# A change to a kernel

A Trainium2 kernel in raw Bass. Each change is traced through the code before it is run; then its result is given, and at the end why.

## The inputs

The reference program's inputs, by name, type and shape:

~~~text
x: float32 [16, 128, 256]
ctx_2048: float32 [16, 128, 256]
mask_BxSxS2_ff0: float32 [16, 128, 128]
g_xattn: float32 [4]
g_ffn: float32 [4]
L0_xattn_Wq: float32 [512, 256]
L0_xattn_Wk: float32 [256, 64]
L0_xattn_Wv: float32 [256, 64]
L0_xattn_Wsk: float32 [256, 64]
L0_xattn_Wsv: float32 [256, 64]
L0_xattn_Wo: float32 [256, 256]
L0_ffn_router_w: float32 [8, 256]
L0_ffn_w1: float32 [8, 256, 128]
L0_ffn_w2: float32 [8, 256, 128]
L0_ffn_w3: float32 [8, 128, 256]
L1_xattn_gamma: float32 []
L1_ffn_gate_w: float32 [8, 256]
L1_ffn_expert_w: float32 [8, 256, 256]
L1_ffn_expert_b: float32 [8, 256]
L2_xattn_wq: float32 [256, 256]
L2_xattn_bq: float32 [256]
L2_xattn_wk: float32 [256, 256]
L2_xattn_bk: float32 [256]
L2_xattn_wv: float32 [256, 256]
L2_xattn_bv: float32 [256]
L2_xattn_wo: float32 [256, 256]
L2_xattn_bo: float32 [256]
L2_ffn_factors: float32 [8, 256, 256]
L2_ffn_bias: float32 [256]
L3_ffn_w12: float32 [8, 256, 256]
L3_ffn_w3: float32 [8, 256, 128]
L3_ffn_router_w: float32 [8, 256]
L3_ffn_expert_bias: float32 [8]
L3_ffn_sw1: float32 [1024, 256]
L3_ffn_sw2: float32 [1024, 256]
L3_ffn_sw3: float32 [256, 1024]
~~~

## The kernel

This version passes the check below. Parts that the changes do not touch are left out, as marked.

~~~python
import numpy as np
from contextlib import ExitStack
import concourse.bass as bass
from concourse import mybir
F32 = mybir.dt.float32
BF16 = mybir.dt.bfloat16
F32R = mybir.dt.float32r
U32 = mybir.dt.uint32
ALU = mybir.AluOpType
ACT = mybir.ActivationFunctionType
AX = mybir.AxisListType
NB = 16
T = 128
C = 256
NC = C // 128
# ... lines 16 to 27 left out
TOP_E = 8
class Flag:
    def __init__(self, sem, per, credit=0, base=0):
        self.sem, self.per, self.credit = sem, per, base + credit
        self.given = credit
    def at(self, item, k):
        return item * self.per + (k + self.credit)
def bass_program(nc, a, out, n_stages=8):
    ctx = ExitStack()
    with ctx:
        def sb(name, shape, dt=F32):
            return ctx.enter_context(nc.sbuf_tensor(name, shape, dt))
        def sem(name):
            return ctx.enter_context(nc.semaphore(name))
        def flag(name, per, credit=0):
            return Flag(sem(name), per, credit)
        def here():
            return (nc.sbuf_base + 31) // 32 * 32
        psum = ctx.enter_context(nc.psum_tensor("psum", [128, 8 * 512], F32))
        def bank(n, k=1):
            return psum[:, 512 * n:512 * (n + k)]
# ... lines 49 to 51 left out
        gates = sb("gates", [128, 9])
# ... lines 53 to 57 left out
        stats = sb("stats", [128, 4, 6])
        mv = sb("mv", [128, 4, 2])
# ... lines 60 to 63 left out
        xnT = sb("xnT", [128, 2, NC, 2 * T])
        zero_ready = sem("zero_ready")
        waited = sem("waited")
        early = here()
        w_attn = sb("w_attn", [128, 2560])
# ... lines 69 to 74 stand in the diff
        kT0 = sb("kT0", [128, HK0 // 2, 2, T], BF16)
        PT = sb("PT", [128, 12 * 512])
# ... lines 77 to 82 stand in the diff
        k_r = sb("k_r", [128, 128])
# ... lines 84 to 92 left out
        arena_at = here()
        arena = sb("arena", [128, 10240 + 3904])
        tail = arena[:, 10240:]
        v0 = arena[:, 10240:14080].rearrange("p (s c w) -> p s c w", s=2, c=3)
        w1a = arena[:, 0:4096].rearrange("p (e c v m) -> p e c v m", e=TOP_E, c=NC, v=2)
        w1b = arena[:, 4096:6144].rearrange("p (e n) -> p e n", e=TOP_E)
        w3e = arena[:, 6144:10240].rearrange("p (c n) -> p c n", c=NC)
# ... lines 100 to 106 left out
        ebias_at = here()
# ... lines 108 to 128 left out
        sil = sb("sil", [128, 2, 2 * T])
        hT = sb("hT", [128, 2, 2 * T])
# ... lines 131 to 146 left out
        cnat = sb("cnat", [128, 2, C])
        cparts_at = here()
        cparts = sb("cparts", [128, 2, 3, C], BF16)
        cres = sb("cres", [128, C])
        wkT = w_attn[:, 0:1024].rearrange("p (c g m) -> p c g m", c=NC, g=4)
# ... lines 152 to 154 left out
        rows4_at = here()
# ... lines 156 to 181 left out
        qoT = sb("qoT", [128, NC, T], BF16)
        def over(at, name, shape, dt=F32):
            return nc.alloc_sbuf_tensor_at(name, shape, dt, offset=at)
# ... lines 185 to 192 stand in the diff
        parts_at = here()
        W7C = W7 // NB
        w7_raw = over(parts_at, "w7_raw", [128, 2, W7C])
        with nc.sbuf_tensor("q_parts", [128, 2, H0, R0], BF16) as q_parts:
# ... lines 197 to 203 left out
        escr = nc.dram_tensor("escr", (3, TOP_E * C), BF16, kind="Internal").ap()
# ... lines 205 to 210 stand in the diff
        shared = {}
        def stage_flags(s, names, n_items=NB):
            for n, per, credit in names:
                count = NB // 2 if n[-1] in "01" else NB if (n, per, credit) in LN else n_items
                if (n, credit) not in shared:
                    shared[n, credit] = [sem(n + (f"_{credit}" if credit else "")), 0]
                entry = shared[n, credit]
                f[s, n] = Flag(entry[0], per, credit, entry[1])
                entry[1] += per * count
# ... lines 220 to 226 left out
        LN = [("stats", 1, 0), ("mv", 1, 0), ("veps", 1, 0), ("rstd", 1, 0), ("xn", 1, 0)]
        stage_flags(0, [
            ("ctx_loaded0", 16, 0), ("ctx_loaded1", 16, 0),
            ("stats", 1, 0), ("mv", 1, 0), ("veps", 1, 0), ("rstd", 1, 0), ("xn", 1, 0), ("xnT_psum", 1, 0), ("xnT", 1, 0),
            ("qkv_psum", 1, 0), ("qkv", 2, 0), ("parts", 8, 0), ("kT_psum", 1, 0), ("qT_psum", 2, 0), ("qkT", 3, 0),
            ("sq", 6, 0), ("mx", 6, 0), ("mparts", 4, 0), ("mxT_psum", 1, 0), ("mxT", 1, 0),
# ... lines 233 to 246 stand in the diff
        ff_flags(1)
        stage_flags(2, LN + [("parts", 5, 0), ("q_stored0", 16, 0), ("q_stored1", 16, 0), ("q_loaded0", 96, 0), ("q_loaded1", 96, 0),
# ... lines 249 to 252 left out
        stage_flags(4, LN + [("ctx_loaded0", 16, 0), ("ctx_loaded1", 16, 0), ("msk_loaded0", 32, 0), ("msk_loaded1", 32, 0), ("msk", 2, 0), ("quant", 6, 0), ("xT_psum", 1, 0), ("xT", 1, 0), ("q_psum", 1, 0), ("k_psum", 1, 0),
                             ("qdve", 3, 0), ("k", 4, 0), ("qT_psum", 1, 0), ("qT", 1, 0), ("sq", 2, 0), ("mx", 2, 0), ("mparts", 4, 0),
# ... lines 255 to 261 stand in the diff
            fl = f[s, "acc"]
# ... lines 263 to 266 left out
        def items(eng, front, back, n=NB, unroll=2):
            front(0, 0, 0)
            with eng.Fori(0, n // unroll - 1) as i:
                for u in range(unroll):
                    back(i * unroll + u, u % 2, lambda v=u: front(i * unroll + (v + 1), (v + 1) % 2, i + (v + 1) // 2))
            for b in range(n - unroll, n):
                nxt = (lambda v=b: front(v + 1, (v + 1) % 2, (v + 1) // 2)) if b + 1 < n else (lambda: None)
                back(b, b % 2, nxt)
        def plain(eng):
            eng.sem_inc(waited, 1)
        def s0_sp_first(sp):
            for b in range(2):
                sp.dma_start(ctxT[:, b], a["ctxT"][:, b]).then_inc(f[0, f"ctx_loaded{b}"].sem, 16)
        def s0_sp(sp):
            F = lambda n: f[0, n]
            def load(b, s):
                sp.dma_start(ctxT[:, s], a["ctxT"][:, b]).then_inc(F(f"ctx_loaded{s}").sem, 16)
# ... lines 284 to 287 left out
        def ln_stats(s, dve, b, slot, i4):
            F = lambda n: f[s, n]
            nc.vector.bn_stats(stats[:, i4], x[:, b]).then_inc(F("stats").sem, 1)
            dve.wait_ge(F("stats").sem, F("stats").at(b, 1))
            plain(dve)
            nc.vector.bn_aggr(mv[:, i4], stats[:, i4]).then_inc(F("mv").sem, 1)
# ... lines 294 to 300 left out
                pool.wait_ge(F("mv").sem, F("mv").at(b, 1))
# ... lines 302 to 312 left out
        def split3(V, eng, src, dst, res, fl, item, k0=0):
# ... lines 314 to 324 left out
        def pipeline(eng, first, body, last, ahead=1, n_items=NB):
            first()
            body(None, 0, ahead, 0, ahead // 2, 0)
            loops = (n_items - 1 - ahead) // 2
            with eng.Fori(0, loops) as i:
                for u in range(2):
                    body(i * 2 + u, i * 2 + (u + 1), i * 2 + (u + 1 + ahead), (u + 1) % 2, i + (1 + u + ahead) // 2, i + (1 + u) // 2)
            for b in range(2 * loops + 1, n_items):
                n = b + ahead if b + ahead < n_items else None
                body(b - 1, b, n, b % 2, n and n // 2, b // 2)
            last(n_items - 1, (n_items - 1) % 2)
# ... lines 336 to 382 left out
            def first():
                ln_stats(0, dve, 0, None, 0)
                ln_apply(0, dve, 0, 0, xn[:, 0, 0])
                split(0, 0)
                dve.wait_ge(loaded_x[1], 16)
# ... lines 388 to 406 left out
            def last(p, s):
                finish(p)
                update(p)
# ... lines 410 to 417 left out
                A.copy(xnT[:, s, :, 0:T], bank(0)[:, 0:C].rearrange("p (c t) -> p c t", c=NC)).then_inc(F("xnT").sem, 1)
# ... lines 419 to 422 left out
            def first():
                copy_xnT(0, 0)
                copy_qkv(0, 0)
# ... lines 426 to 442 left out
        def s0_pe(pe):
# ... lines 444 to 451 left out
                t.then_inc(F("xnT_psum").sem, 1)
# ... lines 453 to 555 left out
                    t.then_inc(F("st").sem, 1)
# ... lines 557 to 564 left out
            def first():
                transpose_xn(0, 0)
                project(0, 0, 0)
                pe.wait_ge(gates_ready, 3)
                pe.wait_ge(loaded_s0, 32)
            def last(p, s):
                values(p, s, (0, 1, 2, 3))
                spread(p)
                output(p)
# ... lines 574 to 596 left out
        def s4_weight_quant(dve, n):
            w, o = n // 2, n % 2
            k = 7 * n
            if n == 0:
                dve.wait_ge(w_loaded[4], 16)
            else:
                dve.wait_ge(wprep.sem, k)
            quant(dve, wq_n[:, w, o], qw[:, w, o], wsc[:, n].rearrange("p a b -> p (a b)"), qt_f[:], wprep, 0, k)
            nc.vector.tensor_scalar(diag[:, n], ident[:], wsc[:, n].rearrange("p a b -> p (a b)")[:, 1:2], None, ALU.mult).then_inc(wprep.sem, 1)
# ... lines 606 to 619 left out
        def s4_weights_pe(pe):
# ... lines 621 to 626 left out
# ... lines 627 to 634 stand in the diff
            F = lambda n: f[st, n]
            pe.wait_ge(F("xn").sem, F("xn").at(2 * p + 1, 1))
            for c in range(NC):
                for u in range(2):
                    t = nc.tensor.transpose(bank(0)[:, 256 * c + 128 * u:256 * c + 128 * (u + 1)], xn[:, s, u, 128 * c:128 * (c + 1)], ident[:])
            t.then_inc(F("xnT_psum").sem, 1)
        def ff_front_act(st, act, p, s):
# ... lines 642 to 648 stand in the diff
            pe.wait_ge(F("xnT").sem, F("xnT").at(p, 1))
            pe.wait_ge(F("lg").sem, F("lg").at(p, 0))
            for u in range(2):
                for c in range(NC):
# ... lines 653 to 657 left out
        ROUTE_STEPS = {1: 8, 3: 8, 7: 15}
        def router_step(st, dve, p, s, k):
# ... lines 660 to 675 left out
                dve.wait_ge(F("tanh").sem, F("tanh").at(p, 1))
# ... lines 677 to 693 left out
            elif name == "weights" and st != 7:
                dve.wait_ge(F("tanh").sem, F("tanh").at(p, 1))
# ... lines 696 to 707 left out
            elif name == "norm":
                t = V.scalar_tensor_tensor(wk[:], wk[:], gates[:, gate:gate + 1], bc(den[:], [128, 2, 2]), ALU.mult, ALU.mult)
            elif name == "spread":
                t = V.tensor_tensor(ohs[:], oh[:], bc(wk[:].unsqueeze(3), [128, 2, 2, TOP_E]), ALU.mult)
# ... lines 712 to 717 stand in the diff
            F = lambda n: f[st, n]
            if st == 7:
                act.wait_ge(F("lg").sem, F("lg").at(p, 1))
                nc.scalar.activation(th[:], lg[:], ACT.Tanh, scale=0.5).then_inc(F("tanh").sem, 1)
# ... lines 722 to 753 stand in the diff
                    pe.wait_ge(F("acc").sem, F("acc").at(b, 0))
# ... lines 755 to 794 stand in the diff
                for j in range(units):
# ... lines 796 to 829 stand in the diff
                if i > 0:
                    dve.wait_ge(acc.sem, acc.at(b, i))
                for u in range(2):
                    t = V.scalar_tensor_tensor(x[:, 2 * b + u], bank(4 + i % 2)[:, C * u:C * (u + 1)], cw[:, s, u, i:i + 1], x[:, 2 * b + u], ALU.mult, ALU.add)
# ... lines 834 to 868 stand in the diff
            def first():
# ... lines 870 to 881 stand in the diff
# ... lines 882 to 885 left out
            pipeline(pe, first, body, lambda p, s: None, n_items=NB // 2)
        def s3_act(act):
# ... lines 888 to 905 stand in the diff
                        for u in range(2):
                            k = 4 * j + 2 * e + u
                            if k >= 2:
# ... lines 909 to 917 stand in the diff
            def body(p, b, n, s, turn, turn_b):
                pe.wait_ge(F("xnT").sem, F("xnT").at(b, 1))
                if n is not None:
                    ff_front_pe(5, pe, n, 1 - s)
                pe.wait_ge(F("acc").sem, F("acc").at(b, -1))
                for u in range(2):
                    for c in range(NC):
                        t = nc.tensor.matmul(bank(2 + s)[:, C * u:C * (u + 1)], xnT[:, s, c, T * u:T * (u + 1)], fsum[:, c], start=(c == 0), stop=(c == NC - 1))
                t.then_inc(F("y").sem, 1)
# ... lines 927 to 931 left out
        def s5_dve(dve):
            F = lambda n: f[5, n]
            V = nc.vector
            def first():
                ff_front_dve(5, dve, 0, 0)
                ff_front_dve(5, dve, 1, 1)
            def body(p, b, n, s, turn, turn_b):
                xs = x[:, bass.ds(2 * b, 2)]
                V.tensor_tensor(xs, xs, fb[:].unsqueeze(1).to_broadcast([128, 2, C]), ALU.add).then_inc(F("bias").sem, 1)
                if n is not None:
                    dve.wait_ge(F("xnT_psum").sem, F("xnT_psum").at(b, 1))
# ... lines 943 to 945 left out
                V.scalar_tensor_tensor(xs, bank(2 + s).rearrange("p (u c) -> p u c", u=2), gs5[:], xs, ALU.mult, ALU.add).then_inc(F("acc").sem, 1)
# ... lines 947 to 975 left out
                    sp.wait_ge(F("st").sem, F("st").at(b, 4))
# ... lines 977 to 1029 left out
                V.scalar_tensor_tensor(q_tmp[64:128], bank(3)[64:128, C:2 * C], gg[64:128], bc_sb[64:128, 0:C], ALU.mult, ALU.mult).then_inc(F("on").sem, 1)
                wait("on", p, 1)
                V.tensor_tensor(x[:, p], x[:, p], q_tmp[:], ALU.add).then_inc(x_done.sem, 1)
            def first():
                for b in range(2):
                    ln_stats(2, dve, b, None, b)
                    operands(b, b)
# ... lines 1037 to 1052 left out
        def s2_act(act):
# ... lines 1054 to 1058 left out
            def body(p, b, n, s, turn, turn_b):
                if p is not None:
                    sums(p)
                for k in range(4):
                    act.wait_ge(F("st").sem, F("st").at(b, k + 1))
                    nc.scalar.activation(PT[:, 1024 * k:1024 * (k + 1)], bank(4 + 2 * (k % 2), 2), ACT.Exp, scale=0.25).then_inc(F("p").sem, 1)
            pipeline(act, lambda: act.wait_ge(v2_ready, 2), body, lambda p, s: sums(p), ahead=2)
        def s2_pe(pe):
# ... lines 1067 to 1086 left out
            def body(p, b, n, s, turn, turn_b):
# ... lines 1088 to 1121 left out
                    t.then_inc(F("st").sem, 1)
            def last(p, s):
                values(p, s, range(8))
                spread(p)
            pipeline(pe, lambda: None, body, last, ahead=2)
        def s4_sp(sp):
            F = lambda n: f[4, n]
            def load(b, s):
                sp.dma_start(ctxT[:, s], a["ctxT"][:, b]).then_inc(F(f"ctx_loaded{s}").sem, 16)
# ... lines 1131 to 1133 left out
            load(1, 1)
# ... lines 1135 to 1141 stand in the diff
            F = lambda n: f[4, n]
            P = nc.gpsimd
            rs = rstd_step(4, pool)
            def split(b, s, turn, wait=True):
                pool.wait_ge(F(f"msk_loaded{s}").sem, F(f"msk_loaded{s}").at(turn, 32))
                plain(pool)
                if wait:
                    pool.wait_ge(F("st").sem, F("st").at(b, -2))
# ... lines 1150 to 1152 left out
                P.tensor_tensor(mskp[:, s, :, 1], msk[:, s], mskp[:, s, :, 0].bitcast(F32), ALU.subtract).then_inc(F("msk").sem, 1)
# ... lines 1154 to 1161 left out
        def s4_dve(dve):
# ... lines 1163 to 1189 left out
                t.then_inc(F("on").sem, 1)
# ... lines 1191 to 1202 left out
            def first():
                ln_stats(4, dve, 0, None, 0)
                quantise(0, 0)
                scale(0, 0)
            def body(p, b, n, s, turn, turn_b):
# ... lines 1208 to 1224 left out
            def last(p, s):
                finish(p)
                update(p, None)
            pipeline(dve, first, body, last)
        def s4_act(act):
# ... lines 1230 to 1246 left out
            def first():
                copy_x(0)
                copy_k(0, 0)
                copy_q(0, 0)
# ... lines 1251 to 1253 left out
            def body(p, b, n, s, turn, turn_b):
# ... lines 1255 to 1268 left out
        def s4_pe(pe):
# ... lines 1270 to 1273 left out
            def transpose_x(b):
                wait("quant", b, 6)
                for c in range(2):
                    t = nc.tensor.transpose(bank(0).bitcast(BF16)[:, 128 * c:128 * (c + 1)], qx[:, 128 * c:128 * (c + 1)], identb[:])
# ... lines 1278 to 1293 stand in the diff
                for g in range(4):
# ... lines 1295 to 1324 left out
            def first():
                transpose_x(0)
                project(0, 0, 0)
                transpose_q(0)
            def body(p, b, n, s, turn, turn_b):
# ... lines 1330 to 1344 left out
                plain(pe)
                nc.tensor.transpose(bank(2).bitcast(BF16)[0:48, 0:128], mxp4[:].rearrange("p r h -> p (r h)"), identb[:]).then_inc(F("mxT_psum").sem, 1)
                for k in range(2):
# ... lines 1348 to 1353 stand in the diff
                            MM(bank(4 + r)[:, 128 * g:128 * (g + 1)], sel4[:, 4 * r + g], mxq4[:], start=False, stop=False, skip_group_check=True)
                    for g in range(4):
                        for r in (2 * k, 2 * k + 1):
                            t = MM(bank(4 + r)[:, 128 * g:128 * (g + 1)], kT4[32 * r:32 * r + 16, s, g], qT4[32 * r:32 * r + 16, s, g], start=False, stop=True, skip_group_check=True)
                    t.then_inc(F("st").sem, 1)
# ... lines 1359 to 1370 left out
            def last(p, s):
                values(p, s)
                transpose_values(p)
                transpose_o(p)
                output(p)
            pipeline(pe, first, body, last)
        def s6_sp(sp):
# ... lines 1378 to 1392 stand in the diff
                    load(i * 2 + (u + 2), u)
        sgm = PT[:, 5120:6144].rearrange("p (s n m) -> p s n m", s=2, n=2)
        def s6_dve(dve):
            F = lambda n: f[6, n]
            def norm(b, s):
                ln_stats(6, dve, b, None, s)
                ln_apply(6, dve, b, s, xn[:, s, 0])
            def first():
                norm(0, 0)
                norm(1, 1)
            def body(p, b, n, s, turn, turn_b):
                if n is not None:
                    dve.wait_ge(F("s_psum").sem, F("s_psum").at(b, 1))
                    norm(n, s)
                dve.wait_ge(F("w7_high").sem, F("w7_high").at(b, 1))
                nc.vector.tensor_tensor(w7l[:, bass.ds(b * W7C, W7C)], w7_raw[:, s], w7h[:, bass.ds(b * W7C, W7C)].bitcast(F32), ALU.subtract).then_inc(F("w7_low").sem, 1)
                dve.wait_ge(F("y").sem, F("y").at(b, 1))
                nc.vector.scalar_tensor_tensor(x[:, b], bank(4 + s)[:, 0:C], gates[:, 3:4], x[:, b], ALU.mult, ALU.add).then_inc(x_done.sem, 1)
            pipeline(dve, first, body, lambda p, s: None, ahead=2)
        def s6_act(act):
            F = lambda n: f[6, n]
            with act.Fori(0, NB // 2) as i:
                for s in range(2):
                    b = i * 2 + s
                    act.wait_ge(F("s_psum").sem, F("s_psum").at(b, 1))
                    nc.scalar.activation(sgm[:, s], bank(2 + s).rearrange("p (n m) -> p n m", n=2), ACT.Sigmoid, scale=float(T) ** -0.5).then_inc(F("s").sem, 1)
                    act.wait_ge(F(f"w7_raw{s}").sem, F(f"w7_raw{s}").at(i, 16))
                    nc.scalar.copy(w7h[:, bass.ds(b * W7C, W7C)], w7_raw[:, s]).then_inc(F("w7_high").sem, 1)
# ... lines 1421 to 1440 stand in the diff
        def ctx_pipeline(pool, fetch):
            rs = rstd_step(0, pool)
            def one(b, u, turn, first, last):
                rs(b, u)
                pool.wait_ge(c_in[u], turn * 16 + 16)
                plain(pool)
                if not first:
                    pool.wait_ge(c_out[u], turn * 16)
                split3(nc.gpsimd, pool, cnat[:, u], lambda n: cparts[:, u, n], cres[:], c_parts, b)
                pool.wait_ge(c_parts.sem, c_parts.at(b, 4))
                pool.dma_start(kscr[b].rearrange("r p n -> p r n"), cparts[:, u]).then_inc(c_out[u], 16)
# ... lines 1452 to 1519 left out
        def _(dve):
# ... lines 1521 to 1542 left out
            V.tensor_tensor(gg[:], gates[:, 1:2], gates[:, 8:9], ALU.mult).then_inc(G.sem, 1)
            dve.wait_ge(G.sem, 1)
            s0_dve(dve)
# ... lines 1546 to 1551 stand in the diff
                if n_stages > 4:
# ... lines 1553 to 1563 left out
            if n_stages > 5:
                stage_over(dve, 5)
                V.tensor_scalar(fb[:], fb[:], gates[:, 6:7], None, ALU.mult).then_inc(G.sem, 1)
# ... lines 1567 to 1635 left out
                        pe.wait_ge(f[6, "w7_low"].sem, NB)
# ... lines 1637 to 1643 left out
    def back(bits):
        return (bits.astype(np.uint32) << 16).view(np.float32)
# ... lines 1646 to 1687 left out
        up = np.stack([gate, value], 2).reshape(-1, NC, 128, 2, 128).transpose(2, 0, 1, 3, 4)
        return up.reshape(128, -1), down.transpose(1, 0, 2).reshape(128, -1)
    up, down = units(inp["L0_ffn_w1"], inp["L0_ffn_w2"], inp["L0_ffn_w3"])
# ... lines 1691 to 1693 left out
    down = np.concatenate([inp["L3_ffn_w3"].transpose(0, 2, 1), inp["L3_ffn_sw3"].T.reshape(8, 128, C)])
# ... lines 1695 to 1741 left out
~~~

## The check

Each version is built for the chip and then run in the instruction-level simulator with its race detector on. The run must end, and the outputs must be finite and agree with the reference within bounds. A version can fail by a data race, a semaphore race, a deadlock, NaN or inf, wrong values, a read of memory that it has not written, or a refusal by the build. The simulator fills memory that was never written with NaN and refuses most reads of bytes that still belong to an earlier tile.

## Change 1, to the kernel above

~~~diff
--- before.py
+++ after.py
@@ -69,6 +69,7 @@
         w0x = w_attn[:, 0:768].rearrange("p (c n) -> p c n", c=NC)
         w0c = w_attn[:, 768:1536].rearrange("p (c n) -> p c n", c=NC)
         w0o = w_attn[0:64, 1536:2560].rearrange("p (g n) -> p g n", g=G0)
+        ext0_at = here()
         ext0 = sb("ext0", [128, HK0 * sum(2 * k for k in KEYS_T)], BF16)
         k_parts = sb("k_parts", [128, 2, 2, HK0, R0], BF16)
         qT0 = sb("qT0", [128, HK0 // 2, NQB, G0, QB], BF16)
@@ -77,6 +78,7 @@
         mxq0 = sb("mxq0", [128, 128], BF16)
         ohq0 = sb("ohq0", [128, 128], BF16)
         ctxT = sb("ctxT", [128, 2, NC, T])
+        q_f_at = here()
         q_f = sb("q_f", [128, 2, C])
         kv_f = sb("kv_f", [128, 2, 2, 128])
         q_r = sb("q_r", [128, C])
@@ -185,8 +187,12 @@
         W7 = 12288
         w7h = over(arena_at, "w7h", [128, W7], F32R)
         w7l = over(early, "w7l", [128, W7], F32R)
-        xnTh = over(rows4_at, "xnTh", [128, 2, NC, 2 * T], F32R)
-        xnTl = over(ebias_at, "xnTl", [128, 2, NC, 2 * T], F32R)
+        xnTh = over(q_f_at, "xnTh", [128, 2, NC, 2 * T], F32R)
+        xnTl = over(arena_at + 4 * (10240 + 2880), "xnTl", [128, 2, NC, 2 * T], F32R)
+        w1h = over(early, "w1h", [128, 6144], F32R)
+        w1l = over(arena_at, "w1l", [128, 6144], F32R)
+        w3h = over(ext0_at, "w3h", [128, NC, 2048], F32R)
+        w3l = over(arena_at + 4 * 6144, "w3l", [128, NC, 2048], F32R)
         hTh = over(xparts_at, "hTh", [128, 4, 2 * T], F32R)
         hTl = over(cparts_at, "hTl", [128, 4, 2 * T], F32R)
         hTf = over(rden_at, "hTf", [128, 4, 2 * T])
@@ -205,6 +211,7 @@
         kscr = nc.dram_tensor("kscr", (NB, 3, 128, C), BF16, kind="Internal").ap()
         qscr = nc.dram_tensor("qscr", (2, 3, 128, C), BF16, kind="Internal").ap()
         ends = {}
+        w1_high, w1_low, w3_high, w3_low = sem("w1_high"), sem("w1_low"), sem("w3_high"), sem("w3_low")
         w_loaded = [sem(f"w_loaded{k}") for k in range(8)]
         prep_w = Flag(sem("prep_w"), 0)
         f = {}
@@ -233,14 +240,16 @@
             ("st", 6, 0), ("p", 6, 2), ("pv", 1, 0), ("rden", 1, 0), ("bc_psum", 1, 0), ("bc", 1, 0), ("oT", 1, 0), ("y", 1, 0)])
         def ff_flags(s):
             n = {1: 8, 3: 4, 5: 1, 7: 16}[s]
-            names = LN + [("xnT_psum", 1, 0), ("xnT", 1, 0), ("y", n, 2 if s in (1, 7) else 0),
+            names = LN + [("xnT_psum", 1, 0), ("xnT", 1, 0), ("y", n, 4 if s in (1, 7) else 0),
                           ("acc", {1: 8, 3: 16, 5: 1, 7: 9}[s], {1: 2, 3: 8, 5: 2, 7: 2}[s])]
             if s == 5:
                 names += [("bias", 1, 0)]
             else:
                 names += [("lg_psum", 1, 0), ("lg", 1, 1), ("route", {1: 7, 3: 7, 7: 14}[s], 0), ("tanh", 1, 0)]
-            if s == 7:
-                names += [("xnTh", 1, 0), ("xnTl", 1, 0), ("hh", n, 0), ("hl", n, 0)]
+            if s != 5:
+                names += [("xnTh", 1, 0), ("xnTl", 1, 0)]
+            if s in (1, 7):
+                names += [("hh", n, 0), ("hl", n, 0)]
             if s in (1, 7):
                 names += [("up", n, 0), ("silu", n, 0), ("h", n, 2)]
             stage_flags(s, names, NB // 2)
@@ -255,7 +264,7 @@
                              ("mxT_psum", 1, 0), ("mxT", 1, 0), ("st", 2, 0), ("p", 2, 2), ("pv", 1, 0), ("pvc", 1, 0), ("pvT", 1, 0), ("rden", 1, 0), ("on", 1, 0),
                              ("oquant", 6, 0), ("oT_psum", 1, 0), ("oT", 1, 0), ("y", 1, 0), ("fin", 2, 0)])
         ff_flags(5)
-        stage_flags(6, LN + [("w7_raw0", 16, 0), ("w7_raw1", 16, 0), ("w7_high", 1, 0), ("w7_low", 1, 0), ("ctx_loaded0", 32, 0), ("ctx_loaded1", 32, 0), ("s_psum", 1, 0), ("s", 1, 0), ("y", 1, 0)])
+        stage_flags(6, LN + [("w7_raw0", 16, 0), ("w7_raw1", 16, 0), ("w7_high", 1, 0), ("w7_low", 1, 0), ("ctx_loaded0", 16, 0), ("ctx_loaded1", 16, 0), ("rows_loaded0", 16, 0), ("rows_loaded1", 16, 0), ("s_psum", 1, 0), ("s", 1, 0), ("y", 1, 0)])
         ff_flags(7)
         ends[0] = (x_done.sem, NB)
         for s in (1, 3, 5, 7):
@@ -627,8 +636,17 @@
             t.then_inc(wprep_pe, 1)
             pe.wait_ge(wprep.sem, 29)
         def ff_front_dve(st, dve, p, s):
+            ff_stats(st, dve, p, s)
+            ff_apply(st, dve, p, s)
+        def ff_stats(st, dve, p, s):
+            F = lambda n: f[st, n]
             for u in range(2):
-                ln_stats(st, dve, 2 * p + u, None, 2 * s + u)
+                nc.vector.bn_stats(stats[:, 2 * s + u], x[:, 2 * p + u]).then_inc(F("stats").sem, 1)
+            for u in range(2):
+                dve.wait_ge(F("stats").sem, F("stats").at(2 * p + u, 1))
+                plain(dve)
+                nc.vector.bn_aggr(mv[:, 2 * s + u], stats[:, 2 * s + u]).then_inc(F("mv").sem, 1)
+        def ff_apply(st, dve, p, s):
             for u in range(2):
                 ln_apply(st, dve, 2 * p + u, 2 * s + u, xn[:, s, u])
         def ff_front_pe(st, pe, p, s):
@@ -642,7 +660,7 @@
             F = lambda n: f[st, n]
             act.wait_ge(F("xnT_psum").sem, F("xnT_psum").at(p, 1))
             nc.scalar.copy(xnT[:, s], bank(0).rearrange("p (c t) -> p c t", c=NC)).then_inc(F("xnT").sem, 1)
-            if st == 7:
+            if st != 5:
                 nc.scalar.copy(xnTh[:, s], bank(0).rearrange("p (c t) -> p c t", c=NC)).then_inc(F("xnTh").sem, 1)
         def router_pe(st, pe, p, s):
             F = lambda n: f[st, n]
@@ -712,6 +730,10 @@
             elif name == "row":
                 t = V.tensor_tensor(cw[:, s], ohs[:, :, 0], ohs[:, :, 1], ALU.add)
             t.then_inc(R.sem, 1)
+        def low_x(st, dve, b, s):
+            F = lambda n: f[st, n]
+            dve.wait_ge(F("xnTh").sem, F("xnTh").at(b, 1))
+            nc.vector.tensor_tensor(xnTl[:, s], xnT[:, s], xnTh[:, s].bitcast(F32), ALU.subtract).then_inc(F("xnTl").sem, 1)
         def router_done(st, dve, p):
             dve.wait_ge(f[st, "route"].sem, f[st, "route"].at(p, ROUTE_STEPS[st] - 1))
         def router_act(st, act, p):
@@ -722,32 +744,26 @@
             else:
                 act.wait_ge(F("route").sem, F("route").at(p, 2))
                 nc.scalar.activation(th[:, :, 0:1], dl[:], ACT.Tanh, scale=0.5).then_inc(F("tanh").sem, 1)
-        WHEN = {1: dict(norm=0, transpose=2, copy=3, router=3, low=None, tanh=5), 7: dict(norm=1, transpose=2, copy=3, router=5, low=5, tanh=7)}
-        STEPS = {1: {4: range(0, 3), 5: range(3, 6), 6: range(6, 8)},
+        WHEN = {1: dict(norm=0, transpose=2, copy=2, router=3, low=3, tanh=5), 7: dict(norm=1, transpose=3, copy=4, router=5, low=5, tanh=7)}
+        STEPS = {1: {4: range(0, 3), 5: range(3, 5), 6: range(5, 7), 7: range(7, 8)},
                  7: {6: range(0, 1), 7: range(1, 3), 8: range(3, 5), 9: range(5, 7), 10: range(7, 9), 11: range(9, 11), 12: range(11, 13), 13: range(13, 15)}}
         def glu_pe(st, pe):
             F = lambda n: f[st, n]
             MM = nc.tensor.matmul
-            units, lag, when = {1: 8, 7: 16}[st], {1: 1, 7: 2}[st], WHEN[st]
+            units, lag, when = {1: 8, 7: 16}[st], 2, WHEN[st]
+            weights = {1: (w1h, w1l), 7: (w7h, w7l)}[st]
             def up(b, s, j):
                 pe.wait_ge(F("h").sem, F("h").at(b, j - 1))
                 for v in range(2):
                     o = bank(2 + j % 2)[:, 256 * v:256 * (v + 1)]
-                    if st == 1:
-                        for c in range(NC):
-                            t = MM(o, w1a[:, j, c, v], xnT[:, s, c], start=(c == 0), stop=(c == NC - 1))
-                    else:
-                        for c in range(NC):
-                            wh, wl = (w[:, 512 * j + 256 * c + 128 * v:512 * j + 256 * c + 128 * (v + 1)] for w in (w7h, w7l))
-                            MM(o, wh, xnTh[:, s, c], start=(c == 0), stop=False)
-                            MM(o, wh, xnTl[:, s, c], start=False, stop=False)
-                            t = MM(o, wl, xnTh[:, s, c], start=False, stop=(c == NC - 1))
+                    for c in range(NC):
+                        wh, wl = (w[:, 512 * j + 256 * c + 128 * v:512 * j + 256 * c + 128 * (v + 1)] for w in weights)
+                        MM(o, wh, xnTh[:, s, c], start=(c == 0), stop=False)
+                        MM(o, wh, xnTl[:, s, c], start=False, stop=False)
+                        t = MM(o, wl, xnTh[:, s, c], start=False, stop=(c == NC - 1))
                 t.then_inc(F("up").sem, 1)
             def down(b, i):
-                if st == 1:
-                    pe.wait_ge(F("h").sem, F("h").at(b, i + 1))
-                else:
-                    pe.wait_ge(F("hl").sem, F("hl").at(b, i + 1))
+                pe.wait_ge(F("hl").sem, F("hl").at(b, i + 1))
                 if i < 8:
                     pe.wait_ge(F("acc").sem, F("acc").at(b, i - 1 if (st == 1 or i >= 2) else -1))
                 elif i == 8:
@@ -755,40 +771,51 @@
                 for u in range(2):
                     o = bank(4 + i % 2 if i < 8 else 6)[:, C * u:C * (u + 1)]
                     first, last = (True, True) if i < 8 else (i == 8 and u == 0, i == units - 1)
-                    if st == 1:
-                        t = MM(o, hT[:, i % 2, T * u:T * (u + 1)], w1b[:, i], start=True, stop=True)
-                    else:
-                        k = W7 // 3 * 2 + C * i
-                        hh, hl = (h[:, i % 4, T * u:T * (u + 1)] for h in (hTh, hTl))
-                        MM(o, hh, w7h[:, k:k + C], start=first, stop=False, skip_group_check=True)
-                        MM(o, hh, w7l[:, k:k + C], start=False, stop=False, skip_group_check=True)
-                        t = MM(o, hl, w7h[:, k:k + C], start=False, stop=last, skip_group_check=True)
+                    k = 512 * units + C * i
+                    wh, wl = (w[:, k:k + C] for w in weights)
+                    hh, hl = (h[:, i % 4, T * u:T * (u + 1)] for h in (hTh, hTl))
+                    MM(o, hh, wh, start=first, stop=False, skip_group_check=True)
+                    MM(o, hh, wl, start=False, stop=False, skip_group_check=True)
+                    t = MM(o, hl, wh, start=False, stop=last, skip_group_check=True)
                 t.then_inc(F("y").sem, 1)
             def first():
                 ff_front_pe(st, pe, 0, 0)
                 router_pe(st, pe, 0, 0)
             def body(p, b, n, s, turn, turn_b):
                 pe.wait_ge(F("xnT").sem, F("xnT").at(b, 1))
-                if st == 7:
-                    pe.wait_ge(F("xnTl").sem, F("xnTl").at(b, 1))
-                for j in range(units + lag):
-                    if j < units:
-                        up(b, s, j)
-                    if j >= lag:
-                        down(b, j - lag)
+                pe.wait_ge(F("xnTl").sem, F("xnTl").at(b, 1))
+                for j in range(units):
+                    if st == 1 and p is None:
+                        pe.wait_ge(w1_low, j + 1)
+                    up(b, s, j)
+                    if j >= 2:
+                        down(b, j - 2)
+                    elif p is not None:
+                        down(p, units - 2 + j)
                     if n is not None:
                         if j == when["transpose"]:
                             ff_front_pe(st, pe, n, 1 - s)
                         if j == when["router"]:
                             router_pe(st, pe, n, 1 - s)
-            pipeline(pe, first, body, lambda p, s: None, n_items=NB // 2)
+            def last(p, s):
+                down(p, units - 2)
+                down(p, units - 1)
+            pipeline(pe, first, body, last, n_items=NB // 2)
         def glu_act(st, act):
             F = lambda n: f[st, n]
             units, when = {1: 8, 7: 16}[st], WHEN[st]
             def high(b, i):
                 act.wait_ge(F("h").sem, F("h").at(b, i + 1))
                 nc.scalar.copy(hTh[:, i % 4], hTf[:, i % 4]).then_inc(F("hh").sem, 1)
+            def split_weights(j):
+                for k, m in ((512 * j, 512), (4096 + C * j, C)):
+                    t = nc.scalar.copy(w1h[:, k:k + m], arena[:, k:k + m])
+                t.then_inc(w1_high, 1)
             def first():
+                if st == 1:
+                    act.wait_ge(w_loaded[1], 16)
+                    split_weights(0)
+                    split_weights(1)
                 ff_front_act(st, act, 0, 0)
                 router_act(st, act, 0)
             def body(p, b, n, s, turn, turn_b):
@@ -796,34 +823,34 @@
                     act.wait_ge(F("up").sem, F("up").at(b, j + 1))
                     act.wait_ge(F("h").sem, F("h").at(b, j - 1))
                     nc.scalar.activation(sil[:, j % 2], bank(2 + j % 2)[:, 0:256], ACT.Silu).then_inc(F("silu").sem, 1)
-                    if st == 7 and j > 0:
+                    if j > 0:
                         high(b, j - 1)
+                    elif p is not None:
+                        high(p, units - 1)
+                    if st == 1 and p is None and j + 2 < units:
+                        split_weights(j + 2)
                     if n is not None:
                         if j == when["copy"]:
                             ff_front_act(st, act, n, 1 - s)
                         if j == when["tanh"]:
                             router_act(st, act, n)
-                if st == 7:
-                    high(b, units - 1)
-            pipeline(act, first, body, lambda p, s: None, n_items=NB // 2)
+            pipeline(act, first, body, lambda p, s: high(p, units - 1), n_items=NB // 2)
         def glu_dve(st, dve):
             F = lambda n: f[st, n]
             V = nc.vector
-            units, lag, when = {1: 8, 7: 16}[st], {1: 1, 7: 2}[st], WHEN[st]
+            units, lag, when = {1: 8, 7: 16}[st], 2, WHEN[st]
             def multiply(b, j):
                 dve.wait_ge(F("silu").sem, F("silu").at(b, j + 1))
-                if st == 1:
-                    dve.wait_ge(F("y").sem, F("y").at(b, j - 1))
-                    V.tensor_tensor(hT[:, j % 2], sil[:, j % 2], bank(2 + j % 2)[:, 256:512], ALU.mult).then_inc(F("h").sem, 1)
-                else:
-                    dve.wait_ge(F("y").sem, F("y").at(b, j - 3))
-                    V.tensor_tensor(hTf[:, j % 4], sil[:, j % 2], bank(2 + j % 2)[:, 256:512], ALU.mult).then_inc(F("h").sem, 1)
+                dve.wait_ge(F("y").sem, F("y").at(b, j - 3))
+                V.tensor_tensor(hTf[:, j % 4], sil[:, j % 2], bank(2 + j % 2)[:, 256:512], ALU.mult).then_inc(F("h").sem, 1)
             def low(b, i):
                 dve.wait_ge(F("hh").sem, F("hh").at(b, i + 1))
                 V.tensor_tensor(hTl[:, i % 4], hTf[:, i % 4], hTh[:, i % 4].bitcast(F32), ALU.subtract).then_inc(F("hl").sem, 1)
-            def low_x(b, s):
-                dve.wait_ge(F("xnTh").sem, F("xnTh").at(b, 1))
-                V.tensor_tensor(xnTl[:, s], xnT[:, s], xnTh[:, s].bitcast(F32), ALU.subtract).then_inc(F("xnTl").sem, 1)
+            def split_weights(j):
+                dve.wait_ge(w1_high, j + 1)
+                for k, m in ((512 * j, 512), (4096 + C * j, C)):
+                    t = V.tensor_tensor(w1l[:, k:k + m], arena[:, k:k + m], w1h[:, k:k + m].bitcast(F32), ALU.subtract)
+                t.then_inc(w1_low, 1)
             def add(b, s, i):
                 acc = F("acc")
                 dve.wait_ge(F("y").sem, F("y").at(b, i + 1))
@@ -834,35 +861,55 @@
                 t.then_inc(acc.sem, 1)
             def first():
                 ff_front_dve(st, dve, 0, 0)
-                if st == 7:
-                    low_x(0, 0)
+                if st == 1:
+                    split_weights(0)
+                low_x(st, dve, 0, 0)
+                if st == 1:
+                    split_weights(1)
                 for k in range(ROUTE_STEPS[st]):
                     router_step(st, dve, 0, 0, k)
             def body(p, b, n, s, turn, turn_b):
-                router_done(st, dve, b)
-                for j in range(units + lag):
-                    if j < units:
-                        multiply(b, j)
-                    if st == 7 and 0 < j <= units:
+                for j in range(units):
+                    multiply(b, j)
+                    if j > 0:
                         low(b, j - 1)
-                    if lag <= j < 8 + lag:
-                        add(b, s, j - lag)
+                    elif p is not None:
+                        low(p, units - 1)
+                    if st == 1 and p is None and j + 2 < units:
+                        split_weights(j + 2)
+                    if j >= 2 and j - 2 < 8:
+                        if j == 2:
+                            router_done(st, dve, b)
+                        add(b, s, j - 2)
+                    elif p is not None and st == 1:
+                        add(p, 1 - s, units - 2 + j)
+                    elif p is not None and j == 1:
+                        add_shared(p)
                     if n is not None:
                         if j == when["norm"]:
-                            ff_front_dve(st, dve, n, 1 - s)
+                            ff_stats(st, dve, n, 1 - s)
+                        if j == when["norm"] + 1:
+                            ff_apply(st, dve, n, 1 - s)
                         if j == when["low"]:
-                            low_x(n, 1 - s)
+                            low_x(st, dve, n, 1 - s)
                         for k in STEPS[st].get(j, ()):
                             router_step(st, dve, n, 1 - s, k)
-                if st == 1 and n_stages > 4 and type(b) is int and b >= NB // 2 - 1:
-                    for q in range(4):
-                        s4_weight_quant(dve, q)
+            def add_shared(p):
+                dve.wait_ge(F("y").sem, F("y").at(p, units))
+                dve.wait_ge(F("acc").sem, F("acc").at(p, 8))
+                V.scalar_tensor_tensor(x[:, bass.ds(2 * p, 2)], bank(6).rearrange("p (u c) -> p u c", u=2), gates[:, 7:8], x[:, bass.ds(2 * p, 2)],
+                                       ALU.mult, ALU.add).then_inc(F("acc").sem, 1)
+            def last(p, s):
+                low(p, units - 1)
                 if st == 7:
-                    dve.wait_ge(F("y").sem, F("y").at(b, units))
-                    dve.wait_ge(F("acc").sem, F("acc").at(b, 8))
-                    V.scalar_tensor_tensor(x[:, bass.ds(2 * b, 2)], bank(6).rearrange("p (u c) -> p u c", u=2), gates[:, 7:8], x[:, bass.ds(2 * b, 2)],
-                                           ALU.mult, ALU.add).then_inc(F("acc").sem, 1)
-            pipeline(dve, first, body, lambda p, s: None, n_items=NB // 2)
+                    add_shared(p)
+                else:
+                    add(p, s, units - 2)
+                    add(p, s, units - 1)
+                    if n_stages > 4:
+                        for q in range(4):
+                            s4_weight_quant(dve, q)
+            pipeline(dve, first, body, last, n_items=NB // 2)
         def s3_pe(pe):
             F = lambda n: f[3, n]
             MM = nc.tensor.matmul
@@ -870,12 +917,19 @@
                 ff_front_pe(3, pe, 0, 0)
                 router_pe(3, pe, 0, 0)
             def body(p, b, n, s, turn, turn_b):
+                pe.wait_ge(F("xnTl").sem, F("xnTl").at(b, 1))
                 for j in range(4):
+                    if p is None:
+                        pe.wait_ge(w3_low, j + 1)
                     pe.wait_ge(F("acc").sem, F("acc").at(b, 4 * j - 4))
                     for u in range(2):
                         o = bank(2 + 2 * (j % 2) + u)
                         for c in range(NC):
-                            MM(o, xnT[:, s, c, T * u:T * (u + 1)], w3e[:, c, 512 * j:512 * (j + 1)], start=(c == 0), stop=False)
+                            xh, xl = (v[:, s, c, T * u:T * (u + 1)] for v in (xnTh, xnTl))
+                            wh, wl = (w[:, c, 512 * j:512 * (j + 1)] for w in (w3h, w3l))
+                            MM(o, xh, wh, start=(c == 0), stop=False)
+                            MM(o, xh, wl, start=False, stop=False)
+                            MM(o, xl, wh, start=False, stop=False)
                         t = MM(o, ones96[:], ebias[:, 512 * j:512 * (j + 1)], start=False, stop=True)
                     t.then_inc(F("y").sem, 1)
                     if n is not None:
@@ -888,18 +942,31 @@
             def front(b, s):
                 ff_front_act(3, act, b, s)
                 router_act(3, act, b)
-            pipeline(act, lambda: front(0, 0), lambda p, b, n, s, turn, turn_b: front(n, 1 - s) if n is not None else None, lambda p, s: None, n_items=NB // 2)
+            def first():
+                for j in range(4):
+                    if j == 1:
+                        front(0, 0)
+                    nc.scalar.copy(w3h[:, :, 512 * j:512 * (j + 1)], w3e[:, :, 512 * j:512 * (j + 1)]).then_inc(w3_high, 1)
+            pipeline(act, first, lambda p, b, n, s, turn, turn_b: front(n, 1 - s) if n is not None else None, lambda p, s: None, n_items=NB // 2)
         def s3_dve(dve):
             F = lambda n: f[3, n]
+            def split_weights(j):
+                dve.wait_ge(w3_high, j + 1)
+                cols = slice(512 * j, 512 * (j + 1))
+                nc.vector.tensor_tensor(w3l[:, :, cols], w3e[:, :, cols], w3h[:, :, cols].bitcast(F32), ALU.subtract).then_inc(w3_low, 1)
             def first():
                 ff_front_dve(3, dve, 0, 0)
+                split_weights(0)
+                low_x(3, dve, 0, 0)
                 for k in range(ROUTE_STEPS[3]):
                     router_step(3, dve, 0, 0, k)
+                for j in range(1, 4):
+                    split_weights(j)
             def body(p, b, n, s, turn, turn_b):
                 acc = F("acc")
                 router_done(3, dve, b)
                 if n is not None:
-                    ff_front_dve(3, dve, n, 1 - s)
+                    ff_stats(3, dve, n, 1 - s)
                 for j in range(4):
                     dve.wait_ge(F("y").sem, F("y").at(b, j + 1))
                     for e in range(2):
@@ -909,9 +976,14 @@
                                 dve.wait_ge(acc.sem, acc.at(b, k - 1))
                             nc.vector.scalar_tensor_tensor(x[:, 2 * b + u], bank(2 + 2 * (j % 2) + u)[:, C * e:C * (e + 1)], cw[:, s, u, 2 * j + e:2 * j + e + 1],
                                                            x[:, 2 * b + u], ALU.mult, ALU.add).then_inc(acc.sem, 1)
-                if n is not None:
-                    for k in range(ROUTE_STEPS[3]):
-                        router_step(3, dve, n, 1 - s, k)
+                            if n is not None and j == 3:
+                                router_step(3, dve, n, 1 - s, 2 * (2 * e + u))
+                                router_step(3, dve, n, 1 - s, 2 * (2 * e + u) + 1)
+                    if n is not None:
+                        if j == 0:
+                            ff_apply(3, dve, n, 1 - s)
+                        if j == 2:
+                            low_x(3, dve, n, 1 - s)
             pipeline(dve, first, body, lambda p, s: None, n_items=NB // 2)
         def s5_pe(pe):
             F = lambda n: f[5, n]
@@ -1135,7 +1207,7 @@
             with sp.Fori(0, NB // 2 - 1) as i:
                 for u in range(2):
                     b = i * 2 + u
-                    sp.wait_ge(F("q_psum").sem, F("q_psum").at(b, 1))
+                    sp.wait_ge(F("k_psum").sem, F("k_psum").at(b, 1))
                     sp.wait_ge(F("msk").sem, F("msk").at(b, 2))
                     load(i * 2 + (u + 2), u)
         def s4_pool(pool):
@@ -1278,16 +1350,16 @@
                 t.then_inc(F("xT_psum").sem, 1)
             def project(b, s, turn):
                 wait(f"ctx_loaded{s}", turn, 16)
-                for g in range(4):
-                    for c in range(2):
-                        t = MM(bank(2)[:, 128 * g:128 * (g + 1)], wkT[:, c, g], ctxT[:, s, c], start=(c == 0), stop=(c == 1))
-                t.then_inc(F("k_psum").sem, 1)
                 for c in range(2):
                     MM(bank(1)[:, C:2 * C], ctxT[:, s, c], wvT[:, c], start=(c == 0), stop=(c == 1))
                 wait("xT", b, 1)
                 for c in range(2):
                     t = MM(bank(1)[:, 0:C], qxT[:, c], qwT[:, 0, c], start=(c == 0), stop=(c == 1))
                 t.then_inc(F("q_psum").sem, 1)
+                for g in range(4):
+                    for c in range(2):
+                        t = MM(bank(2)[:, 128 * g:128 * (g + 1)], wkT[:, c, g], ctxT[:, s, c], start=(c == 0), stop=(c == 1))
+                t.then_inc(F("k_psum").sem, 1)
             def transpose_q(b):
                 wait("qdve", b, 3)
                 qv = qpad[:].rearrange("p h d -> p (h d)")
@@ -1348,6 +1420,7 @@
                     wait("mx", b, k + 1)
                     for r in (2 * k, 2 * k + 1):
                         add_mask(s, 1, r)
+                    for r in (2 * k, 2 * k + 1):
                         if r == 0:
                             wait("mxT", b, 1)
                         for g in range(4):
@@ -1378,15 +1451,19 @@
             F = lambda n: f[6, n]
             def load(b, s):
                 sp.dma_start(ctxT[:, s], a["ctxT"][:, b]).then_inc(F(f"ctx_loaded{s}").sem, 16)
-                sp.dma_start(cnat[:, s], a["ctx"][:, b]).then_inc(F(f"ctx_loaded{s}").sem, 16)
+            def load_rows(b, s):
+                sp.dma_start(cnat[:, s], a["ctx"][:, b]).then_inc(F(f"rows_loaded{s}").sem, 16)
             def load_w(b, s):
                 sp.dma_start(w7_raw[:, s], a["w7"][:, bass.ds(b * W7C, W7C)]).then_inc(F(f"w7_raw{s}").sem, 16)
             for b in range(2):
                 load(b, b)
+                load_rows(b, b)
                 load_w(b, b)
             stage_over(sp, 6)
             with sp.Fori(0, NB // 2 - 1) as i:
                 for u in range(2):
+                    sp.wait_ge(F("s_psum").sem, F("s_psum").at(i * 2 + u, 1))
+                    load_rows(i * 2 + (u + 2), u)
                     sp.wait_ge(F("w7_low").sem, F("w7_low").at(i * 2 + u, 1))
                     load_w(i * 2 + (u + 2), u)
                     sp.wait_ge(F("y").sem, F("y").at(i * 2 + u, 1))
@@ -1421,20 +1498,22 @@
         def s6_pe(pe):
             F = lambda n: f[6, n]
             MM = nc.tensor.matmul
-            def front(b, s, turn):
+            def scores(b, s, turn):
                 pe.wait_ge(F("xn").sem, F("xn").at(b, 1))
-                pe.wait_ge(F(f"ctx_loaded{s}").sem, F(f"ctx_loaded{s}").at(turn, 32))
+                pe.wait_ge(F(f"rows_loaded{s}").sem, F(f"rows_loaded{s}").at(turn, 16))
                 for n in range(2):
                     t = MM(bank(2 + s)[:, C * n:C * (n + 1)], xn[:, s, 0, 128 * n:128 * (n + 1)], cnat[:, s], start=True, stop=True)
                 t.then_inc(F("s_psum").sem, 1)
-            def back(b, s, nxt):
-                nxt()
+            def body(p, b, n, s, turn, turn_b):
+                if n is not None:
+                    scores(n, 1 - s, turn)
+                pe.wait_ge(F(f"ctx_loaded{s}").sem, F(f"ctx_loaded{s}").at(turn_b, 16))
                 pe.wait_ge(F("s").sem, F("s").at(b, 1))
                 pe.wait_ge(x_done.sem, b + (3 * NB - 1))
                 for n in range(2):
                     t = MM(bank(4 + s)[:, 0:C], ctxT[:, s, n], sgm[:, s, n], start=(n == 0), stop=(n == 1))
                 t.then_inc(F("y").sem, 1)
-            items(pe, front, back)
+            pipeline(pe, lambda: scores(0, 0, 0), body, lambda p, s: None)
         c_in = [sem("c_in0"), sem("c_in1")]
         c_parts = Flag(sem("c_parts"), 4)
         c_out = [sem("c_out0"), sem("c_out1")]
@@ -1546,6 +1625,9 @@
             if n_stages > 1:
                 stage_over(dve, 1)
                 dve.wait_ge(loaded_later, LOADS_1)
+                if n_stages > 2:
+                    for u in range(2):
+                        dve.wait_ge(c_out[u], 16 * (NB // 2))
                 glu_dve(1, dve)
             if n_stages > 2:
                 stage_over(dve, 2)
~~~

### Trace

1. Hunks in order.
 - `ext0_at`, `q_f_at`: offsets recorded.
 - `xnTh` moves to `q_f_at` and `xnTl` to the arena end. `w1h` goes at `early`, `w1l` at `arena_at`, `w3h` at `ext0_at`, `w3l` at arena float 6144.
 - Four semaphores `w1_high`, `w1_low`, `w3_high`, `w3_low`.
 - Flags: `y` credit 4, `xnTh`/`xnTl` in stages 1, 3, 7, `hh`/`hl` in stages 1, 7, `rows_loaded0/1`.
 - `ff_front_dve` splits into `ff_stats` and `ff_apply`; `low_x` becomes common.
 - `glu_pe/act/dve`: stage 1 takes the three-product form, and the last two `down` calls move into the next item.
 - `s3_*`: split weights, router steps between adds.
 - `s4`: SP waits on `k_psum`, `project` is reordered, the mask loop is split.
 - `s6`: rows load on their own semaphore, PE uses `pipeline`.
 - DVE waits on `c_out` before stage 1.

2. Sizes. `xnTh` is 2*2*256*4 = 4096 bytes; `q_f` is 2048 and `kv_f` 2048, an exact fit. `xnTl` starts at float 13120 and ends at 14144 = 10240 + 3904, the arena's end. In stage 7 `w7h` ends at float 12288, so `xnTl` is clear of it. Does `w7l` (49152 bytes from `early`) reach `xnTh`? `sgm` in `PT` and then `ctxT` are live while `w7l` is written in stage 6, and `q_f` is allocated after both. A passing `w7l` therefore ends below `q_f_at`.

3. In-place splits. `w1l` lies on floats 0..6143, the bytes of `w1a` and `w1b`. ACT copies `arena[:, k:k + m]` to `w1h` and increments `w1_high`. DVE waits `w1_high, j + 1`, then writes the same columns it reads. The chunks 512j..+512 and 4096+256j..+256 are disjoint over j = 0..7. PE waits `w1_low, j + 1` before `up(b, s, j)` in the first item, and `down(b, i)` comes two steps later, so both of its chunks are ready. `w3l` is arena floats 6144..10239, exactly `w3e`, guarded likewise for 4 column blocks.

4. Do the split and the pipeline deadlock in item 0? ACT `first` waits `w_loaded[1]`, makes chunks 0 and 1, then waits for `xnT_psum`. DVE has already issued stats and apply before `split_weights(0)`, so PE can transpose. In the body, chunk j+2 follows `high(b, j-1)`, which needs h(j-1) from DVE. That multiply needs silu(j-1), already issued. At j = 0 chunk 2 needs nothing of DVE. The chain moves.

5. Hand-over between items, b = 1. PE: up(1,0), down(0,6), up(1,1), down(0,7). down(0,6) needs low(0,6), done at DVE j = 7 of item 0. down(0,7) needs low(0,7), which runs at DVE j = 0 after multiply(1,0); that needs up(1,0), issued earlier on PE. high(0,7) follows silu(1,0) on ACT. `add(p, 1 - s, 6)` and `add(.., 7)` then wait for y counts 7 and 8. Slot `hTf[j % 4]` waits `y.at(b, j - 3)`: real 8b + j - 3, meaning down j-4 has finished; for b = 1, j = 0 that is down(0,4), issued at PE j = 6. Banks 4 and 5 wait on `acc` real 8b+i-1, so add i-2 is done. `last` drains downs 6 and 7, high 7, low 7 and both adds on all three engines.

6. Next item's front, stage 1: stats at DVE j = 0, apply at 1, PE transpose at 2, ACT copy at 2, `low_x` at 3. Can the transpose overwrite bank 0 while ACT still copies the second time? PE's body has waited `xnTl.at(b, 1)`, which follows `xnTh(b)`; both copies are complete. Old `xnT` slot readers are up(p, 0..7), ahead of the transpose on PE, and MATMULs complete in program order (the Trainium skill's TensorE page). Router steps 0..2 at j = 4 follow `router_pe` at 3; `tanh` at ACT j = 5 needs route 2, given at DVE j = 4. `cw` slot 1-s gets its row at j = 7, after adds of p at j = 0, 1.

7. Stage 7: `add_shared(p)` at j = 1 waits y(p,16), which down(p,15) gives at PE j = 1. down(b,0) and down(b,1) wait `acc.at(b, -1)`, satisfied by add 7 of p, so no cycle. Bank 6 is rewritten from i = 8 on, after down(b,2) has waited 9b+1, hence after the shared add of p.

8. Stage 3: DVE `low_x` after j = 2 waits on PE's transpose, whose j is on left-out lines. Even at PE j = 3, PE needs only the adds of j = 0, 1, already made. Router steps at j = 3 come after the adds they follow. The PE group mixes f32r products with the bias matmul under one `start` and one `stop`; accumulation is in fp32 PSUM.

9. `hTl` covers 4096 bytes from `cparts_at`: `cparts` 3072 and `cres` 1024, which Pool uses in `ctx_pipeline`. Does it collide in stage 1? DVE waits each `c_out[u]` for 16*8 = 128, the total of 8 stores per slot, each issued after `c_parts` is complete. That closes it.

10. Stage 4: `k_psum` now comes last and covers all readers of `ctxT`; SP waits on it. `first` on ACT shows `copy_x` before `copy_k`, so the added dependence on `xT` makes no cycle there. No wait stood between the reordered matmuls.

11. Stage 6: `pipeline` with ahead 1 gives turn 0 for n = 1, i+1 for n = 2i+2 and 2i+3, and turn_b 7 for b = 15. `rows_loaded` and `ctx_loaded` each step 16 per turn. `load_rows` waits `s_psum(b)`, the only read of `cnat[:, s]`. scores(n) reuses a bank whose sigmoid was awaited as `s(b-1)` in the previous body.

12. Remaining risk: `w1h` covers `w_attn` in stage 1, where `wkT` of stage 4 also lives; when SP loads that is left out. ACT's stage 3 reads of `w3e` likewise rest on a load that is not printed. Neither can be settled here.

13. Weighing: every printed chain closes and no printed line shows a fault. The riskiest printed access is `hTl` over Pool's `cparts`, closed by `dve.wait_ge(c_out[u], 16 * (NB // 2))`. A data race over `w_attn` would be the likeliest failure. The forecast is a pass.

Verdict before the run: it passes the check (chance of passing: 64 in 100).

### Result

The version passed the check.

## Why change 1 passed

A near version failed with a data race:

~~~text
RaceCondition: Single-core race (core 0)
WRITE(hTl_58) without proper synchronization with prior op READ(cparts) that updates c_out0 to 128, but this WRITE only waited on c_out0 >= 112. The prior op is SDMA packets on SWDGE queue 0 (qPoolDynamic) engines 0,1,2,3,4,5,6,7,8,9,10,11,12,13,14,15 (#35 on engine 0).
Prior Instruction I-5278 :  PL DMACopy wait:S[c_parts]>=60 out=[dt.bfloat16@kscr_set+1376256:[[256, 128], [32768, 3], [1, 256]]] in=[dt.bfloat16@cparts_set:[[1536, 128], [256, 3], [1, 256]]] queue=qPoolDynamic mode=Copy oob_is_err=True cce_op=AluOpType.bypass single_packet=False ant_dge_precooked=False  update:S[c_out0]+=16
[cut]
~~~

From that version to this one (the hunks that bear on the fault; 9 others are left out):

~~~diff
--- before.py
+++ after.py
@@ -1594,4 +1626,7 @@
                 stage_over(dve, 1)
                 dve.wait_ge(loaded_later, LOADS_1)
+                if n_stages > 2:
+                    for u in range(2):
+                        dve.wait_ge(c_out[u], 16 * (NB // 2))
                 glu_dve(1, dve)
             if n_stages > 2:
~~~

`hTl` is laid at `cparts_at`: its 4096 bytes cover `cparts` (3072) and `cres` (1024). The context pipeline on Pool reads `cparts` with an asynchronous DMA, `pool.dma_start(kscr[b].rearrange("r p n -> p r n"), cparts[:, u]).then_inc(c_out[u], 16)`. Stage 1 now writes `hTl` in `low`, so those stores must have finished reading.

The near version's message names that pair. Its store waits `c_parts` >= 60, which is 4*14 + 4, and its offset 1376256 is 14*98304: item 14, the eighth store of slot 0, which raises `c_out0` to 128. The `hTl` write was ordered only after 112, the value Pool itself awaits with `turn * 16` at turn 7 before refilling slot 0. The write is likely the one in `low(0, 0)`; the message does not give the unit.

The passing version adds, before `glu_dve(1, dve)`, `dve.wait_ge(c_out[u], 16 * (NB // 2))`, that is 128 for each of the two slots. The Trainium skill's DMA page supplies the rule: only the full completion count means that the transfer has landed, so 112 says nothing of the eighth store. `cres` is covered too, since each store follows a wait for all four `c_parts` increments of its item. Nine other hunks differ too; they are left out above as not bearing on the fault.

On a chip. No chip run of this version is shown, and a pass in the simulator leaves that open.

The trace in hindsight. The forecast was right. Step 9 decided it: it found `hTl` over `cparts` and `cres` and closed it with the 128 wait.

Step 4 is false in "At j = 0 chunk 2 needs nothing of DVE": ACT makes chunk 2 after waiting for `up` of unit 0, which PE issues only after DVE's `w1_low` and `xnTl` increments. DVE makes those in `first` without needing chunk 2, so the chain still moves.

Step 6 is false in "Old `xnT` slot readers are up(p, 0..7)": `up` now reads `xnTh` and `xnTl`; a printed reader of `xnT` is `low_x`, whose `xnTl` increment PE awaits before that item's units.

Step 10 is false in "No wait stood between the reordered matmuls": `wait("xT", b, 1)` stood in `project`, and the `mxT` wait stood between the two `add_mask` calls at k = 0.

Steps 8, 10 and 12 leaned partly on left-out lines. The pass settles step 12's doubts about `w_attn` and `w3e` in the simulator only.

When a buffer laid over another stage's staging area gets an earlier first write, count the DMAs that still read the old bytes and check that the write is ordered after the full final count on each slot's semaphore, not only after the count the refilling engine awaited.
